# A change to a kernel

A Trainium2 kernel in raw Bass. Each change is traced through the code before it is run; then its result is given, and at the end why.

## The inputs

From the reference program:

~~~python
kernel_name = 'mk_gnn_ffn_d1_gnn_r8_481e9d'
~~~

The reference program's inputs, by name, type and shape:

~~~text
x: float32 [12500, 256]
src: int32 [200000]
dst: int32 [200000]
edge_weight: float32 [200000]
L0_gnn_W1: float32 [256, 256]
L0_gnn_b1: float32 [256]
L0_gnn_W2: float32 [256, 256]
L0_gnn_b2: float32 [256]
L0_ffn_W1: float32 [256, 1024]
L0_ffn_b1: float32 [1024]
L0_ffn_Wg: float32 [1024, 8]
L0_ffn_bg: float32 [8]
L0_ffn_Wd: float32 [8, 1024, 256]
L0_ffn_bd: float32 [8, 256]
~~~

## The kernel

This version passes the check below. Parts that the changes do not touch are left out, as marked.

~~~python
import concourse.bass as bass
from concourse import mybir
from contextlib import ExitStack
P = 128
def bass_gnn_then_routed_ffn(
    nc: bass.Bass,
    x: bass.AP,
    src: bass.AP,
    dst: bass.AP,
    edge_weight: bass.AP,
    gnn_W1: bass.AP,
    gnn_b1: bass.AP,
    gnn_W2: bass.AP,
    gnn_b2: bass.AP,
    ffn_W1: bass.AP,
    ffn_b1: bass.AP,
    ffn_Wg: bass.AP,
    ffn_bg: bass.AP,
    ffn_Wd: bass.AP,
    ffn_bd: bass.AP,
    out: bass.AP,
):
    f32, i32, i16 = mybir.dt.float32, mybir.dt.int32, mybir.dt.int16
    ALU, ACT, AX = mybir.AluOpType, mybir.ActivationFunctionType, mybir.AxisListType
    N, C = x.shape
    E = dst.shape[0]
    HID = ffn_W1.shape[1]
    NX = ffn_Wg.shape[1]
    KC = C // P
    KH = HID // P
    T = 4
    GE = T * P
    W = 96
    SLOTS = 8
    HALF = SLOTS // 2
    ITERS = -(-E // (GE * SLOTS))
    NG = ITERS * SLOTS
    NH = NG // HALF
    NB = -(-N // P)
# ... lines 40 to 46 stand in the diff
    HA = (NB - LATE) // 2
    CLEAR = AGG * 17 // 32
    GCH = -(-NG // P)
    AHEAD = 4
    TBL = NG + AHEAD * HALF
    FULL_ROWS = E // GE
    LAST_EDGES = E - FULL_ROWS * GE
    FIRST_GATHERS = [max(1, -(-(E - (NG - 1 - u) * GE) // P)) if E < (NG - u) * GE else T for u in range(HALF)]
    FEWER = [T - n for n in FIRST_GATHERS] + [0] * HALF
    BODY = (GCH - 1) * P
    TAILG = NG - BODY
    NT = NB + NX - 1
    QB = 4
    RING = 2 * QB
    LB = 7
    PAY = HID + C
    FAR = float(NT * P)
    PG = P + NX
    PERB = 512 // PG
    FUSED = 2 * PERB
    EPS = 1e-5
    PACK = 14
    KWIN = (N - 1) // W
    LNT = 7
    LNR = LNT * P
    LNC = NB // LNT
    RAWI = LNC // 2 + 1
    LNSHORT = LNC * LNR - N
    assert NH - 1 + LEAD >= NB and LATE + 2 * HA == NB
    assert SLOTS == 2 * HALF and HALF == 4 and NB < 256 and NPAD < (1 << PACK)
    assert NB % (2 * LB) == 0 and C + (KH - FUSED) * P <= 512 and 0 < TAILG <= 32 and FULL_ROWS > BODY
# ... lines 78 to 84 left out
    with ctx:
# ... lines 86 to 91 left out
        aggT = sb("aggT", [P, KC, AGG])
# ... lines 93 to 97 left out
        S = sb("S", [P, HALF, T, W])
# ... lines 99 to 103 left out
        wg1 = sb("wg1", [P, KC, C])
        wg2 = sb("wg2", [P, KC, C])
        w1 = sb("w1", [P, KC, HID])
        identg = sb("identg", [P, KH, PG])
        b1col = sb("b1col", [P, KH])
        brow = sb("brow", [P, 2 * C + NX])
        zb = sb("zb", [P, C])
        ident = sb("ident", [P, P])
        flip = sb("flip", [P, P])
        ones = sb("ones", [P, P])
        upto = sb("upto", [P, P])
        zeros = sb("zeros", [P, KC, P])
        stage = sb("stage", [P, KC, P])
# ... lines 117 to 119 left out
        HT = work[:, 0:HID].rearrange("p (k n) -> p k n", k=KH)
        hid = work[:, HID:2 * HID].rearrange("p (k n) -> p k n", k=KH)
        payh = work[:, 2 * HID:3 * HID]
        w0 = 3 * HID
        xnT = work[:, w0:w0 + C].rearrange("p (k n) -> p k n", k=KC)
        xn2, x1, xb = (work[:, w0 + C * n:w0 + C * (n + 1)] for n in (1, 2, 3))
# ... lines 126 to 128 left out
        bstat = sb("bstat", [P, 6])
        bmv = sb("bmv", [P, 2])
        bstd = sb("bstd", [P, 2])
        lgpart = sb("lgpart", [P, 2, NX])
        LG = sb("LG", [P, NB + DEPTH + 1, NX])
        lgflat = LG[:, :, :].rearrange("p b e -> p (b e)")
        lg0 = 0
        def of_logits(*shape):
# ... lines 137 to 141 left out
            assert lg0 <= (NB + DEPTH + 1) * NX
# ... lines 143 to 171 left out
        def gate(n):
            return rflat[:, n * NB * NX:(n + 1) * NB * NX].rearrange("p (b e) -> p b e", e=NX)
        def per_node(n):
            return rflat[:, 7 * NB * NX + n * NB:7 * NB * NX + (n + 1) * NB]
        wdk = flat[:, 0:NX * KH * C].rearrange("p (k xc) -> p k xc", k=KH)
        o1 = NX * KH * C
# ... lines 178 to 186 left out
        HTx = work[:, 0:2 * HID].rearrange("p (b k n) -> p b k n", b=2, k=KH)
        assert KC == 2 and max(o3 + QB * PAY, o4 + NRING * LB * NT) <= KC * AGG and 6 * RW + 8 * GCH <= KC * AGG
        assert 8 * GCH * P <= 16 * C and 7 * NB * NX + 16 * NB <= SLOTS * T * C
        pA = ps("pA", [P, 2, 512])
        pZ = ps("pZ", [P, 512])
        pT = ps("pT", [P, 512])
        pB = ps("pB", [P, 1024])
        pC = ps("pC", [P, 1024])
        pOV = pZ[:, C:C + KC * W]
# ... lines 196 to 199 left out
        pLG = pZ[:, C + KC * W:C + KC * W + NX]
        def group_sum(u):
            at = u % 2 * C
            return pA[:, u // 2, at:at + KC * W]
# ... lines 204 to 250 left out
        s_elu = [sem(f"elu_ready_{l}") for l in range(2)]
        s_free = [sem(f"elu_store_done_{l}") for l in range(2)]
# ... lines 253 to 255 left out
        s_xb = sem("x_block_loaded")
        s_tick = sem("dve_tick_step")
        s_var2 = sem("block_variance_ready")
        s_std2 = sem("block_std_ready")
        s_xn2 = sem("block_normalised")
        s_xT = sem("block_transposed")
        s_xTc = sem("block_transpose_copied")
        s_hT = sem("hidden_ready")
        s_hb = sem("hidden_biased")
        s_gelu = sem("hidden_activated")
        s_log = sem("logits_ready")
        s_lgp = sem("logits_parts_ready")
        s_lg = sem("logits_copied")
# ... lines 269 to 273 left out
        s_dlog = sem("logits_less_max_ready")
        s_gexp = sem("gate_exp_ready")
        s_oh = sem("choice_ready")
        s_rank = sem("ranks_ready")
# ... lines 278 to 309 left out
        class Steps:
            def __init__(self, eng, semaphore):
                self.eng, self.sem, self.base, self.n = eng, semaphore, 0, 0
            def then(self, ins, own=False):
                self.n += 1
                ins.then_inc(self.sem, 1)
                (hold if own else need)(self.eng, self.sem, self.base + self.n)
        def within(value, low, high):
            return nc.s_assert_within(value, low, high, skip_runtime_bounds_check_because=
                                      "windows end at the group's largest dst, which is below the number of nodes")
# ... lines 320 to 326 left out
        def flows(k, j):
            return not isinstance(j, int) or j - k < NB
# ... lines 329 to 341 left out
        def _(sp):
# ... lines 343 to 358 left out
            for to, frm in ((wg1, gnn_W1), (wg2, gnn_W2), (w1, ffn_W1),
                            (identg[:, :, P:PG], ffn_Wg)):
                sp.dma_start(to[:, :, :], frm.rearrange("(k p) n -> p k n", p=P)).then_inc(s_w, 16)
            for at, frm in ((0, gnn_b1), (C, gnn_b2), (2 * C, ffn_bg)):
                n = frm.shape[0]
                sp.dma_start(brow[:, at:at + n], frm.rearrange("(a n) -> a n", a=1).to_broadcast([P, n]))\
                  .then_inc(s_w, 16)
            with nc.allow_non_contiguous_dma(reason="1024 bias values, once"):
                sp.dma_start(b1col[:, :], ffn_b1.rearrange("(k p) -> p k", p=P)).then_inc(s_w, 16)
            sp.sem_inc(s_free[0], 1)
            sp.wait_ge(s_elu[0], 2)
            sp.sem_inc(s_free[0], 1)
            with sp.Fori(0, NB) as b:
                sp.wait_ge(s_elu[0], b + 3)
                sp.dma_start(h1_d[block_of(b), :], hout).then_inc(s_h1st, 16)
                sp.wait_ge(s_h1st, 16 * (b + 1))
                sp.sem_inc(s_free[0], 1)
            sp.sem_inc(s_free[1], 1)
            sp.sem_inc(s_payfree, 1)
            sp.wait_ge(s_elu[1], 1)
            def load_x(j):
                if isinstance(j, int) and j == 0:
                    sp.dma_start(xb[0:LAST, :], x[(NB - 1) * P:N, :]).then_inc(s_xb, 16)
                else:
                    sp.dma_start(xb, x[block_of(j), :]).then_inc(s_xb, 16)
            load_x(0)
            def blocks_io(j, load=None, x1_rows=True, hidden_rows=True):
                if x1_rows or load is not None:
                    sp.wait_ge(s_elu[1], j + 2)
                if load is not None:
                    load()
                if x1_rows:
                    sp.dma_start(pay_d[block_of(j - 1), HID:PAY], x1).then_inc(s_x1st, 16)
                    sp.wait_ge(s_x1st, 16 * j)
                sp.sem_inc(s_free[1], 1)
                sp.wait_ge(s_payc, j + 2)
                if hidden_rows:
                    sp.dma_start(pay_d[block_of(j - DEPTH), 0:HID], payh).then_inc(s_payst, 16)
                    sp.wait_ge(s_payst, 16 * (j - DEPTH + 1))
                sp.sem_inc(s_payfree, 1)
            for j in range(DEPTH):
                blocks_io(j, lambda: load_x(j), x1_rows=j > 0, hidden_rows=False)
            with sp.Fori(DEPTH, NB) as j:
                blocks_io(j, lambda: load_x(j))
            for j in range(NB, NB + DEPTH):
                blocks_io(j, x1_rows=j == NB)
            sp.wait_ge(s_stage[1], NB + 1)
            for k in range(KH):
                sp.dma_start(wdk[:, k, :].rearrange("p (x c) -> p x c", x=NX),
                             ffn_Wd[:, k * P:(k + 1) * P, :].rearrange("x p c -> p x c")).then_inc(s_wd, 16)
            sp.dma_start(bd, ffn_bd.rearrange("x (a c) -> a (x c)", a=1).to_broadcast([P, NX * C])).then_inc(s_wd, 16)
# ... lines 410 to 415 left out
        def _(pool):
# ... lines 417 to 419 left out
            pool.memset(ones[:, :], 1.0).then_inc(s_const, 1)
            pool.memset(zeros[:, :, :], 0.0).then_inc(s_const, 1)
            pool.wait_ge(s_const, 2)
            pool.affine_select(out=ident[:, :], in_=ones[:, :], compare_op=ALU.is_equal, fill=0.0, base=0,
                               pattern=[[-1, P]], channel_multiplier=1).then_inc(s_const, 1)
            pool.affine_select(out=flip[:, :], in_=ones[:, :], compare_op=ALU.is_equal, fill=0.0, base=-(P - 1),
# ... lines 426 to 499 left out
        def _(act):
            def copy_table(n):
# ... lines 502 to 505 left out
                act.activation((tsrc, twgt, tdst)[n // GCH][:, :, at:at + cnt],
                               pB[:, (n % 2) * 512:(n % 2 + 1) * 512].rearrange("p (t g) -> p t g", t=T)[:, :, 0:cnt],
                               ACT.Copy).then_inc(s_tcopied, 1)
            act.wait_ge(s_const, 2)
            act.activation(aggT[:, 1, CLEAR:], zeros[:, 0, 0:1].to_broadcast([P, AGG - CLEAR]), ACT.Copy)\
               .then_inc(s_aggclear, 1)
            for n in range(3 * GCH):
                copy_table(n)
            act.wait_ge(s_const, NCONST)
            act.wait_ge(s_grow, 1)
            act.wait_ge(s_tcopied, 3 * GCH)
            act.activation(aggT[:, 0, :], zeros[:, 0, 0:1].to_broadcast([P, AGG]), ACT.Copy).then_inc(s_aggclear, 1)
            def stage_block(layer, j, h):
                act.wait_ge(s_add[layer], HALF * h + HALF)
                hold(act, s_z[layer], j + 1)
                act.activation(stage[:, :, :], aggT[:, :, block_of(j)],
                               ACT.Copy).then_inc(s_stage[layer], 1)
            def exponent(layer, j):
                act.wait_ge(s_zb[layer], j + 2)
                act.wait_ge(s_elu[layer], j + 1)
                act.activation(zneg[:, :], zb[:, :], ACT.Relu, scale=-1.0).then_inc(s_zneg[layer], 1)
                act.wait_ge(s_zneg[layer], j + 1)
                act.activation(zexp[:, :], zneg[:, :], ACT.Exp, scale=-1.0).then_inc(s_zexp[layer], 1)
            def tick1(j, h):
                if flows(0, j):
                    stage_block(0, j, h)
                exponent(0, j)
                if flows(0, j):
                    hold(act, s_stage[0], j + 2)
                    act.activation(aggT[:, :, block_of(j)], zeros[:, :, :], ACT.Copy).then_inc(s_blkclear, 1)
            def tick2(j, h):
                if flows(0, j):
# ... lines 538 to 556 stand in the diff
                at = c * LNR - ((c + 3) >> 4) * LNSHORT - ((c + 2) >> 4) * LNR
                return bass.ds(at if isinstance(c, int) else nc.s_assert_within(
                    at, 0, N - LNR, skip_runtime_bounds_check_because="the last chunk ends at the last row"), LNR)
            def load_chunk(c, buf):
                act.dma_start(xc[buf], x[chunk_rows(c), :].rearrange("(p t) f -> p t f", t=LNT)).then_inc(s_xin, 16)
            def row_root(pair, s):
                act.wait_ge(s_var, pair + 1)
                act.activation(std[:, s:s + 2, :], mv[:, s:s + 2, :, 1], ACT.Sqrt, bias=epsc[:, :]).then_inc(s_std, 1)
            def row_normalise(pair, s):
                act.wait_ge(s_nmr, pair + 1)
                for n in range(2):
                    for t in range(T):
                        last = act.activation(rows[:, s + n, t, :], rows[:, s + n, t, :], ACT.Identity,
                                              bias=nmr[:, s + n, t:t + 1], scale=rstd[:, s + n, t:t + 1])
                    last.then_inc(s_na, 1)
            def chunk_root(c):
                act.wait_ge(s_xvar, c + 1)
                act.activation(xstd[:, :], xmv[:, :, 1], ACT.Sqrt, bias=epsc[:, :]).then_inc(s_xstd, 1)
            def chunk_normalise(c, buf):
                act.wait_ge(s_xnmr, c + 1)
                for t in range(LNT):
                    last = act.activation(xc[buf][:, t, :], xc[buf][:, t, :], ACT.Identity,
                                          bias=xnmr[:, t:t + 1], scale=xrstd[:, t:t + 1])
                last.then_inc(s_xna, 1)
            def chunk_store(c, buf):
                hold(act, s_xna, c + 1)
                act.dma_start(xn_d[chunk_rows(c), :].rearrange("(p t) f -> p t f", t=LNT), xc[buf])\
                   .then_inc(s_xst, 16)
            row_root(0, 0)
# ... lines 586 to 591 left out
            chunk_root(0)
            def raw_half(i, half, with_chunk):
                h = 2 * i + half
                ahead = (1 - half) * HALF
                if with_chunk:
                    hold(act, s_xst, 16 * h + 1)
                    load_chunk(h + 1, 1 - half)
                row_root(2 * h + 2, ahead)
                row_normalise(2 * h + 2, ahead)
                if with_chunk:
                    chunk_normalise(h, half)
                    chunk_store(h, half)
                    chunk_root(h + 1)
                row_root(2 * h + 3, ahead + 2)
                row_normalise(2 * h + 3, ahead + 2)
            with act.Fori(0, LNC // 2) as i:
                for half in range(2):
                    raw_half(i, half, True)
            for half in range(2):
                raw_half(RAWI - 1, half, False)
            act.wait_ge(s_xin, 16 * (LNC + 1))
            act.preload_act_table(ACT.Exp)
            for layer in range(2):
                with act.Fori(0 if layer else RAWI, ITERS) as i:
                    for half in range(2):
                        h = 2 * i + half
                        _, start, end = half_flags(act, layer, h)
                        ticks(act, start, end, lambda j: (tick1, tick2)[layer](j, h))
                _, start, end = half_flags(act, layer, NH)
# ... lines 621 to 632 stand in the diff
            for c in range(NB // LB):
                n = c % NRING
                need(act, s_lmm, c - NRING + 1)
                act.wait_ge(s_in, c + 1)
                for k in range(LB):
                    last = act.activation(tile_is[:, n, k, :], in_tile[n][:, k, :], ACT.Copy,
                                          scale=NUM[:, c * LB + k:c * LB + k + 1])
                last.then_inc(s_tile, 1)
            act.wait_ge(s_gT, 1)
            act.activation(stage[0:NB, 0, :], pG, ACT.Copy).then_inc(s_gTc, 1)
            def copy_half(t, b2):
                act.wait_ge(s_eT, t + 1)
                act.wait_ge(s_y, t + 1)
                act.activation(HTx[:, b2, 0:KH // 2, :],
                               (pB, pC)[b2][:, 0:512].rearrange("p (k n) -> p k n", k=KH // 2),
                               ACT.Copy).then_inc(s_eTa, 1)
            with act.Fori(0, NT // 2) as i:
                for b2 in range(2):
                    copy_half(2 * i + b2, b2)
            copy_half(NT - 1, 0)
        @block.vector
        def _(dve):
            v = nc.vector
            tc = Steps(dve, s_tchain)
            tc.then(v.memset(epsc[:, :], EPS))
            v.memset(aggT[:, 1, 0:CLEAR], 0.0).then_inc(s_aggclear, 1)
            def stage_idx(layer, h, at):
                to = idx[:, bass.ds(at, 1), :, :].rearrange("p a g t -> p (a g) t")
                v.tensor_copy(to, tsrc[:, :, bass.ds(h * HALF, HALF)].rearrange("p t g -> p g t"))\
# ... lines 662 to 696 left out
            v.tensor_copy(identg[:, :, 0:P], ident[:, :].unsqueeze(1).to_broadcast([P, KH, P])).then_inc(s_const, 1)
# ... lines 698 to 706 left out
            def overflow(layer, g, base):
                ws, we = overflow_windows(dve, g)
                with dve.If(ws < we):
                    with dve.Fori(ws, we) as w:
# ... lines 711 to 721 left out
                        v.tensor_tensor(far, far, pOV.rearrange("p (k n) -> p k n", k=KC), ALU.add)\
# ... lines 723 to 740 left out
            def add_group(layer, h, u, base):
# ... lines 742 to 744 left out
                v.tensor_tensor(to, to, group_sum(u).rearrange("p (k n) -> p k n", k=KC), ALU.add)\
# ... lines 746 to 749 left out
            def row_statistics(pair, s, value):
                for n in range(2):
                    dve.wait_ge(s_gath[0][s + n], value - 16 * FEWER[s + n])
                    for t in range(T):
                        last = v.bn_stats(stats[:, s + n, t, :], rows[:, s + n, t, :])
                last.then_inc(s_st, 1)
                hold(dve, s_st, pair + 1)
                for n in range(2):
                    for t in range(T):
                        last = v.bn_aggr(mv[:, s + n, t, :], stats[:, s + n, t, :])
                last.then_inc(s_var, 1)
            def row_scales(pair, s):
                dve.wait_ge(s_std, pair + 1)
                v.reciprocal(rstd[:, s:s + 2, :], std[:, s:s + 2, :]).then_inc(s_rstd, 1)
                dve.wait_ge(s_rstd, pair + 1)
                v.scalar_tensor_tensor(out=nmr[:, s:s + 2, :], in0=mv[:, s:s + 2, :, 0], scalar=-1.0,
                                       in1=rstd[:, s:s + 2, :], op0=ALU.mult, op1=ALU.mult).then_inc(s_nmr, 1)
            def chunk_statistics(c, buf):
                dve.wait_ge(s_xin, 16 * (c + 1))
                for t in range(LNT):
                    last = v.bn_stats(xstats[:, t, :], xc[buf][:, t, :])
                last.then_inc(s_xs, 1)
                hold(dve, s_xs, c + 1)
                for t in range(LNT):
                    last = v.bn_aggr(xmv[:, t, :], xstats[:, t, :])
                last.then_inc(s_xvar, 1)
            def chunk_scales(c):
                dve.wait_ge(s_xstd, c + 1)
                v.reciprocal(xrstd[:, :], xstd[:, :]).then_inc(s_xrstd, 1)
                dve.wait_ge(s_xrstd, c + 1)
                v.scalar_tensor_tensor(out=xnmr[:, :], in0=xmv[:, :, 0], scalar=-1.0, in1=xrstd[:, :],
                                       op0=ALU.mult, op1=ALU.mult).then_inc(s_xnmr, 1)
            def z_biased(layer, j):
# ... lines 783 to 788 stand in the diff
                dve.wait_ge(s_zneg[layer], j + 1)
                v.tensor_scalar(zb[:, :], zb[:, :], 0.0, None, ALU.max).then_inc(s_eln[layer], 1)
                if layer == 0:
                    dve.wait_ge(s_free[0], j + 1)
                dve.wait_ge(s_eln[layer], j + 1)
                dve.wait_ge(s_zexp[layer], j + 2)
                return v.scalar_tensor_tensor(out=to, in0=zexp[:, :], scalar=-1.0, in1=zb[:, :],
                                              op0=ALU.add, op1=ALU.add)
            def tick1(j):
                z_biased(0, j)
                elu(0, j, hout).then_inc(s_elu[0], 1)
            bc = Steps(dve, s_tick)
            def logits_before(j):
                dve.wait_ge(s_payc, j + 1)
                dve.wait_ge(s_log, j + 1)
                v.tensor_reduce(lgpart[:, 0, :], pF[:, :, :, P:PG].rearrange("p b c e -> p e b c"),
                                axis=AX.XY, op=ALU.add)
                v.tensor_tensor(lgpart[:, 1, :], pLG, brow[:, 2 * C:2 * C + NX], ALU.add).then_inc(s_lgp, 1)
# ... lines 807 to 843 stand in the diff
            dve.wait_ge(s_grow, 1)
            LOr, HIr, NVf, INC, STA = grow(1, i32), grow(0), grow(2), grow(3), grow(4)
            tc.then(v.tensor_copy(LOr[:, 0:NG], pROW[0]))
            tc.then(v.tensor_copy(NVf[:, 0:NG], pROW[1]))
            tc.then(v.tensor_scalar(HIr[:, 0:NG], NVf[:, 0:NG], float(W), float(W - 1), ALU.mult, ALU.add))
            tc.then(v.tensor_tensor(HIr[:, 0:NG], HIr[:, 0:NG], pROW[0], ALU.add))
            tc.then(v.tensor_scalar(HIr[:, 0:NG], HIr[:, 0:NG], float(N - 1), None, ALU.min))
            tc.then(v.tensor_tensor_scan(INC[:, 0:NG], NVf[:, 0:NG], NVf[:, 0:NG], 0.0, ALU.add, ALU.bypass))
            tc.then(v.tensor_tensor(STA[:, 0:NG], INC[:, 0:NG], NVf[:, 0:NG], ALU.subtract))
            for r, frm in ((0, STA), (1, INC)):
                tc.then(v.tensor_copy(wins[0:1, :, r], frm[:, 0:NG]))
            LO4 = LOr[:, 0:NG].rearrange("o (h g) -> o h g", g=HALF)
            for r in range(2):
                pair = regs[0:1, 0:NH, 1 + r]
                tc.then(v.tensor_scalar(pair, LO4[:, :, 2 * r + 1], PACK, None, ALU.logical_shift_left))
                tc.then(v.tensor_tensor(pair, pair, LO4[:, :, 2 * r], ALU.bitwise_or))
            A, B, R = grow(5), grow(6), grow(7, i32)
            FL = grow(2)
            FLX = (grow(1), grow(2))
            A1 = grow(7)
            tc.then(v.memset(work[0:1, 5 * GCH * P:7 * GCH * P], -float(P)))
            tc.then(v.tensor_reduce(A[:, 0:NH], HIr[:, 0:NG].rearrange("o (h g) -> o h g", g=HALF),
                                    axis=AX.X, op=ALU.max))
            d = 1
            while d <= NH:
                tc.then(v.tensor_tensor(B[:, 0:NH + 1], A[:, 0:NH + 1], A[:, d:d + NH + 1], ALU.max))
                A, B, d = B, A, 2 * d
            tc.then(v.tensor_copy(R[:, 0:NH], A[:, 1:NH + 1]))
            tc.then(v.tensor_scalar(R[:, 0:NH], R[:, 0:NH], 7, None, ALU.arith_shift_right))
            tc.then(v.tensor_copy(A[:, 0:NH], R[:, 0:NH]))
            tc.then(v.tensor_scalar(A[:, 0:NH], A[:, 0:NH], -1.0, float(NB - 1), ALU.mult, ALU.add))
            row_scales(0, 0)
            tc.then(v.tensor_scalar(B[:, 0:NH], tnum[0:1, 0:NH], float(LEAD), None, ALU.add))
            tc.then(v.tensor_tensor(A[:, 0:NH], A[:, 0:NH], B[:, 0:NH], ALU.min))
            tc.then(v.tensor_scalar(A1[:, 0:NH], tnum[0:1, 0:NH], 2.0, -4.0 * (RAWI - 1), ALU.mult, ALU.add))
# ... lines 879 to 885 left out
            for word, ends, to in ((0, A1, 3), (1, A, 0)):
                F = FLX[word]
                tc.then(v.tensor_tensor(F[:, 1:NH + 1], F[:, 1:NH + 1], ends[:, 0:NH], ALU.add))
                tc.then(v.scalar_tensor_tensor(out=F[:, 2:NH + 1], in0=ends[:, 0:NH - 1], scalar=256.0,
                                               in1=F[:, 2:NH + 1], op0=ALU.mult, op1=ALU.add))
# ... lines 891 to 894 left out
            v.memset(bmv[:, :], 1.0).then_inc(s_regs, 1)
            for sm in (s_zb[0], s_zb[1], s_xn2, s_hb, s_elu[0], s_elu[1], s_var2, s_xTc, s_lg):
# ... lines 897 to 900 left out
            for layer in range(2):
# ... lines 902 to 940 left out
                def add_half(i, half, later):
# ... lines 942 to 945 left out
                    ticks(dve, start, end, (tick1, tick2)[layer])
# ... lines 947 to 959 left out
                ticks(dve, start, end, (tick1, tick2)[layer])
# ... lines 961 to 963 left out
            DLg, EXg, SCg, OHg, CNTg, INCg, PLg = (gate(n) for n in range(7))
            MXg, EMg, SMg, RSg, GATEg, SMXg, VAL, ATg, FARV, PLACE, TIL, LAN, NUM = (per_node(n) for n in range(13))
            PLi, TLi = (per_node(n).bitcast(i32) for n in (13, 14))
            EARLY, LAST_ONES, ALL = slice(LATE, NB), slice(0, LATE), slice(0, NB)
            def wide(a, b):
                return a[:, b].unsqueeze(2).to_broadcast([P, b.stop - b.start, NX])
            def across(a, b):
                return a.unsqueeze(1).to_broadcast([P, b.stop - b.start, NX])
            def less_max(b):
                gc.then(v.tensor_reduce(MXg[:, b], LG[:, b, :], axis=AX.X, op=ALU.max))
                v.tensor_tensor(DLg[:, b, :], LG[:, b, :], wide(MXg, b), ALU.subtract).then_inc(s_dlog, 1)
            def largest(b):
                gc.then(v.tensor_reduce(EMg[:, b], EXg[:, b, :], axis=AX.X, op=ALU.max))
                gc.then(v.tensor_tensor(SCg[:, b, :], EXg[:, b, :], wide(EMg, b), ALU.is_equal))
            def preferred(b):
                gc.then(v.tensor_tensor(SCg[:, b, :], SCg[:, b, :], across(prefer[:, :], b), ALU.mult))
                gc.then(v.tensor_reduce(SMXg[:, b], SCg[:, b, :], axis=AX.X, op=ALU.max))
            def one_choice(b):
                gc.then(v.tensor_tensor(SCg[:, b, :], SCg[:, b, :], wide(SMXg, b), ALU.is_equal))
            def valid_choice(b):
                v.tensor_tensor(OHg[:, b, :], SCg[:, b, :], wide(VAL, b), ALU.mult).then_inc(s_oh, 1)
            def gate_sums(b):
                gc.then(v.tensor_reduce(SMg[:, b], EXg[:, b, :], axis=AX.X, op=ALU.add))
                gc.then(v.reciprocal(RSg[:, b], SMg[:, b]))
            def running(experts, b):
                for e in experts:
                    last = v.tensor_tensor_scan(INCg[:, b, e], CNTg[:, b, e], CNTg[:, b, e], 0.0, ALU.add, ALU.bypass)
                gc.then(last)
            def chosen_places(b):
                gc.then(v.tensor_tensor(PLg[:, b, :], PLg[:, b, :], OHg[:, b, :], ALU.mult))
# ... lines 994 to 1011 stand in the diff
                                     pA[:, n, 0:HA * NX].rearrange("p (b e) -> p b e", e=NX))
            last.then_inc(s_cnt, 1)
            dve.wait_ge(s_cnt, 1)
            running(range(0, 5), EARLY)
            logits_before(NB + DEPTH)
            dve.wait_ge(s_lg, NB + DEPTH + 2)
            less_max(LAST_ONES)
            running(range(5, NX), EARLY)
            dve.wait_ge(s_gexp, 2)
            largest(LAST_ONES)
            preferred(LAST_ONES)
            one_choice(LAST_ONES)
            valid_choice(LAST_ONES)
            dve.wait_ge(s_rank, 2)
            for n in range(2):
                b = slice(LATE + n * HA, LATE + (n + 1) * HA)
                last = v.tensor_tensor(PLg[:, b, :], INCg[:, b, :],
                                       pA[:, n, 0:HA * NX].rearrange("p (b e) -> p b e", e=NX), ALU.add)
            gc.then(last)
            chosen_places(EARLY)
            dve.wait_ge(s_rank, 3)
            late_counts, late_ranks = (p[:, 0:LATE * NX].rearrange("p (b e) -> p b e", e=NX) for p in (pC, pB))
            gc.then(v.tensor_copy(CNTg[:, 0:LATE, :], late_counts))
            gc.then(v.tensor_tensor(CNTg[:, 0, :], CNTg[:, 0, :], INCg[:, NB - 1, :], ALU.add))
            running(range(NX), LAST_ONES)
            n_e, tiles, ends, starts, first = (zexp[:, 8 * n:8 * n + NX] for n in range(5))
            ti, tj = (zexp[:, 8 * n:8 * n + NX].bitcast(i32) for n in (5, 6))
            assert NX == 8
            gc.then(v.tensor_scalar(n_e, INCg[:, LATE - 1, :], float(P - 1), None, ALU.add))
# ... lines 1041 to 1043 left out
            gc.then(v.tensor_tensor_scan(ends, tiles, tiles, 0.0, ALU.add, ALU.bypass))
            gc.then(v.tensor_tensor(starts, ends, tiles, ALU.subtract))
            gc.then(v.tensor_scalar(first, starts, float(P), None, ALU.mult))
            gc.then(v.tensor_tensor(PLg[:, 0:LATE, :], INCg[:, 0:LATE, :], late_ranks, ALU.add))
            chosen_places(LAST_ONES)
            gc.then(v.tensor_tensor(PLg, OHg, across(first, ALL), ALU.mult))
            gc.then(v.tensor_reduce(PLACE, PLg, axis=AX.X, op=ALU.add))
            gc.then(v.tensor_tensor(PLACE, PLACE, ATg, ALU.add))
            gc.then(v.tensor_tensor(PLACE, PLACE, FARV, ALU.add))
# ... lines 1053 to 1055 left out
            gc.then(v.scalar_tensor_tensor(out=LAN, in0=TIL, scalar=-float(P), in1=PLACE,
                                           op0=ALU.mult, op1=ALU.add))
            for c in range(NB // LB):
# ... lines 1059 to 1061 left out
                def blocks(a, width):
                    return a[:, c * LB:c * LB + LB].unsqueeze(2).to_broadcast([P, LB, width])
                v.tensor_tensor(in_tile[n], tnum[:, :].unsqueeze(1).to_broadcast([P, LB, NT]),
                                blocks(TIL, NT), ALU.is_equal).then_inc(s_in, 1)
                v.tensor_tensor(lane_is[:, n, :, :], iota_p[:, :].unsqueeze(1).to_broadcast([P, LB, P]),
                                blocks(LAN, P), ALU.is_equal).then_inc(s_lane, 1)
                if c == 1:
                    gate_sums(LAST_ONES)
# ... lines 1070 to 1072 left out
            et.then(v.tensor_scalar(lists[:, :], pL, float(N), None, ALU.add))
# ... lines 1074 to 1080 left out
            for e in range(1, NX):
                et.then(v.tensor_scalar(tmp, tnum[0:1, :], starts[:, e:e + 1], None, ALU.is_ge))
                et.then(v.tensor_tensor(ex, ex, tmp, ALU.add))
            v.tensor_scalar(etab[0:1, :], ex, float(C), None, ALU.mult).then_inc(s_etr, 1)
            dve.wait_ge(s_wd, 16 * (KH + 1))
            dve.wait_ge(s_etr, 1)
            def copy_half(t, b2):
                dve.wait_ge(s_eT, t + 1)
                v.tensor_copy(HTx[:, b2, KH // 2:KH, :],
                              (pB, pC)[b2][:, 512:1024].rearrange("p (k n) -> p k n", k=KH // 2)).then_inc(s_eTd, 1)
            def output(t, q, nth):
                ec = dve.value_load(etab[0:1, bass.ds(t, 1)], min_val=0, max_val=(NX - 1) * C)
                dve.wait_ge(s_y, t + 3)
                v.tensor_tensor(obuf[:, q, :], pA[:, q % 2, 0:C], bd[:, bass.ds(ec, C)], ALU.add).then_inc(s_yb, 1)
                dve.wait_ge(s_gg[q], 16 * nth)
                dve.wait_ge(s_yb, t + 1)
                v.scalar_tensor_tensor(out=obuf[:, q, :], in0=obuf[:, q, :], scalar=gates[:, q:q + 1],
                                       in1=payx[:, q, HID:PAY], op0=ALU.mult, op1=ALU.add).then_inc(s_o, 1)
# ... lines 1099 to 1110 left out
        def _(pe):
            mm = nc.tensor.matmul
# ... lines 1113 to 1115 left out
            def transposed(n, rowtable, c):
                cnt = P if c < GCH - 1 else TAILG
                need(pe, s_tcopied, n - 1)
                for t in range(T):
                    at = (n % 2) * 512 + t * P
                    last = nc.tensor.transpose(pB[:, at:at + cnt], rowtable[0:cnt, c, t * P:(t + 1) * P],
# ... lines 1122 to 1129 left out
            for c in range(GCH):
                pe.wait_ge(s_rel, c + 1)
                transposed(2 * GCH + c, rrel, c)
            pe.wait_ge(s_gvec, 1)
            for c in range(GCH):
                cnt = P if c < GCH - 1 else TAILG
                at = NG - c * P - cnt
                for to, vector in zip(pROW, (gvec(0), gvec(3))):
                    last = mm(to[:, at:at + cnt], vector[0:cnt, c:c + 1], flip[0:cnt, P - cnt:P],
                              start=True, stop=True)
            last.then_inc(s_grow, 1)
            pe.wait_ge(s_tcopied, 3 * GCH)
            pe.wait_ge(s_regs, 1)
            pe.wait_ge(s_const, NCONST)
            for sm in (s_xT, s_hT, s_z[0], s_z[1], s_log, s_hback):
                pe.sem_inc(sm, 1)
            pe.sem_inc(s_y, 2)
            def products(slot, Sx, to, semaphore):
                for k in range(KC):
                    for t in range(T):
                        last = mm(to[:, k * W:(k + 1) * W], rows[:, slot, t, k * P:(k + 1) * P], Sx[:, t, :],
                                  start=(t == 0), stop=(t == T - 1))
                last.then_inc(semaphore, 1)
            def z_part(layer, j):
                wg = (wg1, wg2)[layer]
                pe.wait_ge(s_stage[layer], j + 2)
                pe.wait_ge(s_zb[layer], j + 2)
                for k in range(KC):
                    last = mm(pZ[:, 0:C], stage[:, k, :], wg[:, k, :], start=(k == 0), stop=(k == KC - 1))
# ... lines 1159 to 1173 stand in the diff
                last.then_inc(s_hback, 1)
                if flows(1, j):
                    pe.wait_ge(s_zb[1], j + 2)
# ... lines 1177 to 1192 stand in the diff
                        last = nc.tensor.transpose(pT[:, k * P:(k + 1) * P], xn2[:, k * P:(k + 1) * P], ident[:, :])
                    last.then_inc(s_xT, 1)
            def rows_ready(layer, i, h, u, half, raw):
                if raw:
                    pe.wait_ge(s_na, HALF * h + u + 1)
                else:
                    pe.wait_ge(s_gath[layer][half * HALF + u], (i + 1) * (16 * T) - 16 * FEWER[half * HALF + u])
            def half_of(layer, i, half, raw, tick):
                h = 2 * i + half
                ovf, start, end = half_flags(pe, layer, h)
                with pe.If(ovf > 0):
                    for u in range(HALF):
                        ws, we = overflow_windows(pe, HALF * h + u)
                        with pe.If(ws < we):
                            with pe.Fori(ws, we) as w:
                                rows_ready(layer, i, h, u, half, raw)
                                pe.wait_ge(s_ovS[layer], w + 1)
                                products(half * HALF + u, Sov, pOV, s_ovmm[layer])
                            pe.wait_ge(s_ovadd[layer], we)
                for u in range(HALF):
                    g = HALF * h + u
                    rows_ready(layer, i, h, u, half, raw)
                    pe.wait_ge(s_S[layer], g + 1)
                    if u % 2 == 0:
                        pe.wait_ge(s_add[layer], g + 2)
                    products(half * HALF + u, S[:, u, :, :], group_sum(u), s_mm[layer])
                if not raw:
                    ticks(pe, start, end, tick)
            pe.wait_ge(s_w, 8 * 16)
            with pe.Fori(0, RAWI) as i:
                for half in range(2):
                    half_of(0, i, half, True, None)
            pe.wait_ge(s_na, HALF * (2 * RAWI + 1))
            for layer, tick in ((0, tick1), (1, tick2)):
                with pe.Fori(0 if layer else RAWI, ITERS) as i:
                    for half in range(2):
                        half_of(layer, i, half, False, tick)
                _, start, end = half_flags(pe, layer, NH)
                ticks(pe, start, end, tick)
            def early(what, n):
                b = slice(LATE + n * HA, LATE + (n + 1) * HA)
                return mm(pA[:, n, 0:HA * NX], what[:, :], gate(3)[:, b, :].rearrange("p b e -> p (b e)"),
                          start=True, stop=True)
            def late(to, what):
                return mm(to[:, 0:LATE * NX], what[:, :], gate(3)[:, 0:LATE, :].rearrange("p b e -> p (b e)"),
# ... lines 1238 to 1255 stand in the diff
            for c in range(NB // LB):
                n = c % NRING
                pe.wait_ge(s_tile, c + 1)
                pe.wait_ge(s_lane, c + 1)
                for k in range(LB):
                    last = mm(pL, lane_is[:, n, k, :], tile_is[:, n, k, :],
                              start=(c == 0 and k == 0), stop=(c == NB // LB - 1 and k == LB - 1))
                last.then_inc(s_lmm, 1)
            pe.wait_ge(s_gfin, 1)
            nc.tensor.transpose(pG, per_node(4), ident[:, :]).then_inc(s_gT, 1)
            pe.wait_ge(s_wd, 16 * (KH + 1))
            pe.wait_ge(s_etr, 1)
            def transpose_tile(i, q):
                pe.wait_ge(s_pg[q], 16 * (i + 1))
                for m in range(KH):
                    last = nc.tensor.transpose((pB, pC)[q % 2][:, m * P:(m + 1) * P],
                                               payx[:, q, m * P:(m + 1) * P], ident[:, :])
                last.then_inc(s_eT, 1)
            def expert(t, q):
                ec = pe.value_load(etab[0:1, bass.ds(t, 1)], min_val=0, max_val=(NX - 1) * C)
                pe.wait_ge(s_o, t + 1)
                pe.wait_ge(s_eTa, t + 1)
                pe.wait_ge(s_eTd, t + 1)
                for m in range(KH):
                    last = mm(pA[:, q % 2, 0:C], HTx[:, q % 2, m, :], wdk[:, m, bass.ds(ec, C)],
                              start=(m == 0), stop=(m == KH - 1))
                last.then_inc(s_y, 1)
            transpose_tile(0, 0)
            with pe.Fori(0, NT // QB) as i:
# ... lines 1285 to 1306 left out
~~~

## The check

Each version is built for the chip and then run in the instruction-level simulator with its race detector on. The run must end, and the outputs must be finite and agree with the reference within bounds. A version can fail by a data race, a semaphore race, a deadlock, NaN or inf, wrong values, a read of memory that it has not written, or a refusal by the build. The simulator fills memory that was never written with NaN and refuses most reads of bytes that still belong to an earlier tile.

## Change 1, to the kernel above

~~~diff
--- before.py
+++ after.py
@@ -40,7 +40,7 @@
     LAST = N - (NB - 1) * P
     NPAD = NB * P
     LEAD = 3
-    DEPTH = 5
+    DEPTH = 3
     AGG = NPAD + W
     LATE = DEPTH + 1
     NRING = 3
@@ -538,19 +538,20 @@
                     stage_block(1, j, h)
                 if flows(1, j):
                     exponent(1, j)
-                if flows(2, j):
-                    act.wait_ge(s_var2, j + 1)
+                act.wait_ge(s_hb, j + 2)
+                act.wait_ge(s_log, j + 1)
+                act.activation(HT, hid, ACT.Gelu).then_inc(s_gelu, 1)
+                if flows(1, j):
+                    act.wait_ge(s_var2, j + 2)
                     act.wait_ge(s_xn2, j + 1)
                     act.activation(bstd[:, 0:1], bmv[:, 1:2], ACT.Sqrt, bias=epsc[:, :]).then_inc(s_std2, 1)
+                if not flows(2, j):
+                    act.preload_act_table(ACT.Exp)
                 act.wait_ge(s_hback, j + 2)
                 act.wait_ge(s_payfree, j + 1)
                 act.activation(payh[:, 0:FUSED * P].rearrange("p (b c n) -> p b c n", b=2, n=P), pF[:, :, :, 0:P],
                                ACT.Copy)
                 act.activation(payh[:, FUSED * P:], pT[:, C:C + (KH - FUSED) * P], ACT.Copy).then_inc(s_payc, 1)
-                if flows(4, j):
-                    act.wait_ge(s_hb, j + 2)
-                    act.wait_ge(s_log, j + 2)
-                    act.activation(HT, hid, ACT.Gelu).then_inc(s_gelu, 1)
             for sm in (s_stage[0], s_zexp[0], s_stage[1], s_zexp[1], s_std2, s_gelu, s_payc):
                 act.sem_inc(sm, 1)
             def chunk_rows(c):
@@ -621,12 +622,11 @@
                 ticks(act, start, end, lambda j: (tick1, tick2)[layer](j, NH))
                 if layer == 0:
                     tick1(NB, None)
-            act.wait_ge(s_dlog, 1)
-            act.activation(gate(1)[:, LATE:, :], gate(0)[:, LATE:, :], ACT.Exp).then_inc(s_gexp, 1)
             for j in range(NB, NB + DEPTH):
                 tick2(j, None)
-                if j == NB + DEPTH - 2:
-                    act.preload_act_table(ACT.Exp)
+                if j == NB:
+                    act.wait_ge(s_dlog, 1)
+                    act.activation(gate(1)[:, LATE:, :], gate(0)[:, LATE:, :], ACT.Exp).then_inc(s_gexp, 1)
             act.wait_ge(s_dlog, 2)
             act.activation(gate(1)[:, 0:LATE, :], gate(0)[:, 0:LATE, :], ACT.Exp).then_inc(s_gexp, 1)
             NUM = per_node(12)
@@ -783,6 +783,8 @@
                 dve.wait_ge(s_z[layer], j + 1)
                 dve.wait_ge(s_zexp[layer], j + 1)
                 dve.wait_ge(s_elu[layer], j + 1)
+                if layer:
+                    dve.wait_ge(s_log, j + 1)
                 v.tensor_tensor(zb[:, :], pZ[:, 0:C], brow[:, layer * C:(layer + 1) * C], ALU.add)\
                  .then_inc(s_zb[layer], 1)
             def elu(layer, j, to):
@@ -807,37 +809,31 @@
                 dve.wait_ge(s_lgp, j + 1)
                 v.tensor_tensor(LG[:, bass.ds(j * -1 + (NB + DEPTH), 1), :].rearrange("p b e -> p (b e)"), lgpart[:, 0, :],
                                 lgpart[:, 1, :], ALU.add).then_inc(s_lg, 1)
-            def tick2(j, between=None):
+            def tick2(j):
                 bc.base, bc.n = 3 * j, 0
                 if flows(1, j):
                     z_biased(1, j)
                 logits_before(j)
-                if between:
-                    between()
-                if flows(3, j):
+                dve.wait_ge(s_hT, j + 1)
+                dve.wait_ge(s_gelu, j + 1)
+                v.tensor_tensor(hid, pB[:, :].rearrange("p (k n) -> p k n", k=KH),
+                                b1col[:, :].unsqueeze(2).to_broadcast([P, KH, P]), ALU.add).then_inc(s_hb, 1)
+                if flows(2, j):
                     dve.wait_ge(s_xT, j + 1)
-                    dve.wait_ge(s_hT, j + 1)
                     v.tensor_copy(xnT, pT[:, 0:C].rearrange("p (k n) -> p k n", k=KC)).then_inc(s_xTc, 1)
-                if flows(4, j):
-                    dve.wait_ge(s_hT, j + 1)
-                    dve.wait_ge(s_gelu, j + 1)
-                    v.tensor_tensor(hid, pB[:, :].rearrange("p (k n) -> p k n", k=KH),
-                                    b1col[:, :].unsqueeze(2).to_broadcast([P, KH, P]), ALU.add).then_inc(s_hb, 1)
                 if flows(1, j):
                     bc.then(elu(1, j, zb[:, :]))
-                if flows(2, j):
+                    dve.wait_ge(s_xb, 16 * (j + 1))
+                    dve.wait_ge(s_free[1], j + 1)
+                    dve.wait_ge(s_xn2, j + 1)
+                    v.tensor_tensor(x1, zb[:, :], xb, ALU.add).then_inc(s_elu[1], 1)
+                    dve.wait_ge(s_elu[1], j + 2)
+                    bc.then(v.bn_stats(bstat[:, :], x1), own=True)
+                    v.bn_aggr(bmv[:, :], bstat[:, :]).then_inc(s_var2, 1)
                     dve.wait_ge(s_std2, j + 2)
                     bc.then(v.reciprocal(bstd[:, 1:2], bstd[:, 0:1]))
                     dve.wait_ge(s_xT, j + 1)
                     v.tensor_scalar(xn2, x1, bmv[:, 0:1], bstd[:, 1:2], ALU.subtract, ALU.mult).then_inc(s_xn2, 1)
-                if flows(1, j):
-                    dve.wait_ge(s_xb, 16 * (j + 1))
-                    dve.wait_ge(s_free[1], j + 1)
-                    dve.wait_ge(s_xn2, j + 2)
-                    v.tensor_tensor(x1, zb[:, :], xb, ALU.add).then_inc(s_elu[1], 1)
-                    dve.wait_ge(s_elu[1], j + 2)
-                    bc.then(v.bn_stats(bstat[:, :], x1), own=True)
-                    v.bn_aggr(bmv[:, :], bstat[:, :]).then_inc(s_var2, 1)
             for u in range(HALF):
                 build_S(0, u, u)
             row_statistics(0, 0, 16 * T)
@@ -994,18 +990,19 @@
                 gc.then(v.tensor_reduce(ATg[:, b], PLg[:, b, :], axis=AX.X, op=ALU.add))
             dve.wait_ge(s_lg, NB + 1)
             dve.wait_ge(s_mm[1], NG + SLOTS)
+            tick2(NB)
             less_max(EARLY)
             gc.then(v.tensor_scalar(VAL, node[:, :], float(N), None, ALU.is_lt))
             gc.then(v.tensor_scalar(FARV, VAL, -FAR, FAR, ALU.mult, ALU.add))
             gc.then(v.tensor_scalar(NUM, node[:, :], -float(N), None, ALU.add))
-            tick2(NB)
+            tick2(NB + 1)
             dve.wait_ge(s_gexp, 1)
-            tick2(NB + 1, lambda: largest(EARLY))
+            largest(EARLY)
             preferred(EARLY)
-            tick2(NB + 2, lambda: one_choice(EARLY))
+            tick2(NB + 2)
+            one_choice(EARLY)
             valid_choice(EARLY)
-            tick2(NB + 3, lambda: gate_sums(EARLY))
-            tick2(NB + 4)
+            gate_sums(EARLY)
             dve.wait_ge(s_rank, 1)
             for n in range(2):
                 last = v.tensor_copy(CNTg[:, LATE + n * HA:LATE + (n + 1) * HA, :],
@@ -1159,15 +1156,27 @@
                 last.then_inc(s_z[layer], 1)
             def tick1(j):
                 z_part(0, j)
+            def hidden(part):
+                for m in part:
+                    for k in range(KC):
+                        last = mm(pB[:, m * P:(m + 1) * P], w1[:, k, m * P:(m + 1) * P], xnT[:, k, :],
+                                  start=(k == 0), stop=(k == KC - 1))
+                return last
             def tick2(j):
-                if flows(4, j - 1):
-                    pe.wait_ge(s_gelu, j + 1)
+                pe.wait_ge(s_lg, j + 2)
+                if flows(0, j):
+                    z_part(1, j)
+                split = KH // 2 if flows(1, j) else KH
+                if flows(2, j):
+                    pe.wait_ge(s_xTc, j + 2)
+                    pe.wait_ge(s_hb, j + 2)
+                    last = hidden(range(split))
+                    if split == KH:
+                        last.then_inc(s_hT, 1)
+                pe.wait_ge(s_gelu, j + 2)
                 pe.wait_ge(s_payc, j + 1)
-                pe.wait_ge(s_lg, j + 2)
                 for m in range(FUSED):
                     mm(pF[:, m // PERB, m % PERB, :], HT[:, m, :], identg[:, m, :], start=True, stop=True)
-                if flows(3, j):
-                    pe.wait_ge(s_xTc, j + 2)
                 for m in range(FUSED, KH):
                     at = C + (m - FUSED) * P
                     last = nc.tensor.transpose(pT[:, at:at + P], HT[:, m, :], ident[:, :])
@@ -1177,16 +1186,9 @@
                 for m in range(FUSED, KH):
                     last = mm(pLG, HT[:, m, :], identg[:, m, P:PG], start=(m == FUSED), stop=(m == KH - 1))
                 last.then_inc(s_log, 1)
-                if flows(3, j):
-                    pe.wait_ge(s_hb, j + 2)
-                    for m in range(KH):
-                        for k in range(KC):
-                            last = mm(pB[:, m * P:(m + 1) * P], w1[:, k, m * P:(m + 1) * P], xnT[:, k, :],
-                                      start=(k == 0), stop=(k == KC - 1))
-                    last.then_inc(s_hT, 1)
-                if flows(0, j):
-                    z_part(1, j)
-                if flows(2, j):
+                if flows(2, j) and split < KH:
+                    hidden(range(split, KH)).then_inc(s_hT, 1)
+                if flows(1, j):
                     pe.wait_ge(s_xn2, j + 2)
                     pe.wait_ge(s_payc, j + 2)
                     for k in range(KC):
@@ -1238,18 +1240,17 @@
                           start=True, stop=True)
             for j in range(NB, NB + DEPTH):
                 tick2(j)
-                if j == NB + DEPTH - 2:
-                    pe.wait_ge(s_oh, 1)
-                    for n in range(2):
-                        last = early(ones, n)
-                    last.then_inc(s_rank, 1)
+            pe.wait_ge(s_oh, 1)
+            for n in range(2):
+                last = early(ones, n)
+            last.then_inc(s_rank, 1)
             pe.wait_ge(s_cnt, 1)
             for n in range(2):
                 last = early(upto, n)
             last.then_inc(s_rank, 1)
             pe.wait_ge(s_oh, 2)
             pe.wait_ge(s_payc, NB + DEPTH + 1)
-            pe.wait_ge(s_hb, NB + 5)
+            pe.wait_ge(s_hb, NB + DEPTH + 1)
             late(pB, upto)
             late(pC, ones).then_inc(s_rank, 1)
             pe.wait_ge(s_xTc, NB + 3)
~~~

### Trace

1. Hunks in order.
 - `DEPTH` 5 to 3, so `LATE` 6 to 4. `HA`, the LG size, the SP loops and the store index follow.
 - ACT `tick2`: Gelu moves before the Sqrt and the payh copies and runs every tick. Sqrt waits `s_var2 >= j+2`.
 - ACT tail: the early Exp moves after tick NB.
 - DVE `z_biased`: new wait on `s_log` for layer 1.
 - DVE `tick2`: hid every tick, then xnT, elu, x1, bn, reciprocal, xn2.
 - DVE tail: three ticks, reordered.
 - PE `tick2`: z_part moves first, and hidden is split in two around the fused matmuls. Touches pZ, pB, pC/pF, pT.
 - PE tail: `early(ones)` after the ticks, and `s_hb` now `NB+DEPTH+1`.

2. Shapes. "1024 bias values" gives HID 1024 and KH 8. KC is 2, so C is 256. With NX 8, PG is 136, PERB 3 and FUSED 6. NB is a multiple of 14 and NPAD < 16384, so NB is at most 126. `LATE + 2*HA == NB` holds with both even. HA*NX is at most 61*8 = 488, inside a 512-column bank. LG loses 16 columns. Whether `lg0 <= (NB + DEPTH + 1) * NX` still holds depends on omitted lines, so nothing is concluded from it.

3. Does depth 3 match the pipeline? In tick j DVE biases the z of block j-1, makes x1 and xn2, and PE transposes xn2. In tick j+1 DVE copies xnT and PE runs hidden. In tick j+2 hid, Gelu, hback and payh follow. So payh in tick j holds block j-3, and SP stores `block_of(j - DEPTH)`. They agree. Logits of block b are copied in tick b+4 at LG index NB+3-(b+4) = NB-1-b, the same mapping as before. EARLY starts at index 4, and tick NB-1 writes index 4, so `s_lg >= NB+1` covers EARLY. `logits_before(NB+3)` writes index 0.

4. Counts. Seeds of 1: s_lg, s_log, s_hT, s_gelu, s_hb, s_xTc, s_xT, s_xn2, s_var2, s_std2, s_payc, s_hback. hid and Gelu run in ticks 0..NB+2, so s_hb ends at NB+4 = `NB + DEPTH + 1`. xnT runs while `flows(2, j)`, ticks 0..NB+1, so s_xTc ends at NB+3, the unchanged tail wait. s_hT is raised in the same NB+2 ticks, and DVE tick NB+2 asks NB+3: exact. s_xT is raised while `flows(1, j)`, up to tick NB, reaching NB+2, which DVE tick NB+1 asks. s_var2 and s_std2 reach j+2 inside tick j. `bc` has three steps per tick (elu, bn_stats, reciprocal), matching `3 * j`.

5. Can tick 0 deadlock? DVE: z_biased needs `s_log >= 1`, seeded. `logits_before(0)` needs payc 1 and log 1. hid needs hT 1 and gelu 1. xnT needs xT 1. elu needs ACT's zneg and zexp, which ACT issues before waiting for `s_hb >= 2`. ACT then runs Gelu with log 1, and waits for var2 2, which DVE gives without PE. Sqrt releases xn2. PE waits lg 2, zb 2, stage 2, xTc 2, hb 2, gelu 2, all available, and raises s_hback to 2. ACT then finishes payc 2, and PE's last wait (xn2 2, payc 2) is met. Each wait points to the previous tick or to an instruction that does not depend back. A middle tick j has the same shape. SP gives `s_free[1]` before it waits for payc of the same j, so x1 is not blocked either.

6. Tail. DVE runs tick NB, then less_max raises s_dlog. ACT does tick NB, waits dlog 1, and runs Exp. DVE tick NB+1 needs ACT tick NB+1, which follows that Exp; dlog was already raised. `largest` waits gexp 1. s_oh follows tick NB+2, and PE waits it after its three ticks. In tick NB+1 PE has split = KH and raises s_hT at once; in NB+2 it runs no hidden. No cycle appears. x1 is stored at j == NB only, and the later SP calls skip the s_elu wait.

7. pZ bank: z_part now precedes pLG. Could DVE read z while PE writes pLG in the same bank? s_z rises first, so without more the read in z_biased(j+1) would overlap. The Trainium skill's PSUM page makes that a collision whatever the columns. The new `dve.wait_ge(s_log, j + 1)` in tick j+1 asks j+2, PE's tick-j logits. pLG's start flag clears bits only, so z data survives. In the other direction, PE's `s_lg >= j+2` puts z_part after DVE's pLG read, and `s_zb` after its z read. Overflow products in pOV are fenced by `s_ovS` and `s_ovadd`, on a PE queue whose matmuls complete in order as the skill's TensorE page states.

8. pB and xnT. hid reads pB after hT j+1, which the second half of hidden raises; PE rewrites pB after `s_hb >= j+2`. DVE overwrites xnT only after that same hT wait, so the delayed second half is finished with it. Each m group opens and closes before the next begins, so no accumulation is broken by the split.

9. pT and pF. hback writes pT after xTc j+2 (DVE's read) and payc j+1 (ACT's earlier read). xT writes after payc j+2. DVE's next pT read needs xT, hence follows ACT's. In tick NB+2 the xTc wait is absent, but DVE reads no pT then. pF is written after lg j+2 and payc j+1, and DVE reads it after payc.

10. SBUF. Gelu overwrites HT after `s_log >= j+1`, the last HT reader. PE reads HT after gelu j+2. hid is rewritten after gelu j+1. bstd is protected by `s_xn2 >= j+1`; bmv is rewritten after the previous std2 wait. xn2 waits xT j+1, and its bmv read is covered by the std2 chain. x1 waits free and xn2 j+1, and bn_stats waits its completion. zb is next written after s_elu j+1. At tick 0 x1 is now written before xn2 reads it.

11. Final matmuls: `late(pB)` follows hb NB+4, and `late(pC)` follows oh 2, after the last logits read. zexp scratch is used after the last elu. The Exp preload only affects the table; Gelu of tick NB+2 precedes it.

12. No fault was found. The riskiest new access is the z read from pZ beside the pLG matmuls, closed by the new s_log wait. Residual doubt lies in omitted lines, such as the LG carve-up. The forecast is a pass.

Verdict before the run: it passes the check (chance of passing: 87 in 100).

### Result

The version passed the check. It also gave the right result on a Trainium2 chip.

## Why change 1 passed

A near version failed with a data race:

~~~text
PsumBankConflict: PSUM bank conflict (core 0): PE WRITE(pZ) and the earlier DVE READ(pZ) both use PSUM bank 2, partitions 0-31, and nothing orders them: the earlier instruction is DVE instruction #3322 and engine PE is only synchronized with DVE instructions through #3320.
Prior Instruction I-12862 : DVE TensorTensor out=[dt.float32@lgpart_set+8:[[16, 128], [1, 8]]] in=[dt.float32@pZ_set+448:[[512, 128], [1, 8]], dt.float32@brow_set+512:[[520, 128], [1, 8]]] op=AluOpType.add  update:S[logits_parts_ready]++1
[cut]
~~~

From that version to this one:

~~~diff
--- before.py
+++ after.py
@@ -1164,4 +1164,5 @@
                 return last
             def tick2(j):
+                pe.wait_ge(s_lg, j + 2)
                 if flows(0, j):
                     z_part(1, j)
@@ -1175,5 +1176,4 @@
                 pe.wait_ge(s_gelu, j + 2)
                 pe.wait_ge(s_payc, j + 1)
-                pe.wait_ge(s_lg, j + 2)
                 for m in range(FUSED):
                     mm(pF[:, m // PERB, m % PERB, :], HT[:, m, :], identg[:, m, :], start=True, stop=True)
~~~

The risky place is the `pZ` bank. PE's `tick2` now runs `z_part(1, j)` first, and its matmuls write `pZ[:, 0:C]`. DVE's `logits_before(j)` reads `pLG`, columns 448 to 455 of the same 2 KiB bank.

`z_part`'s own `pe.wait_ge(s_zb[layer], j + 2)` covers only DVE's z read, which precedes `logits_before`. What closes the gap is `pe.wait_ge(s_lg, j + 2)` at the head of `tick2`. With its seed of 1, `s_lg` reaches j+2 in DVE's tick j, by an add that first waits for `s_lgp`, the semaphore the `pLG` read raises.

The near version had that same wait only after `z_part`. Its message names the pair: a PE write of `pZ` against the TensorTensor reading `pZ_set+448` and raising `logits_parts_ready`. PE was synchronized through #3320, not the reader #3322.

Before the change, `z_part` stood after the `s_lg` wait, so the order already held.

The deciding rule is the PSUM page's: two engines in one bank and quadrant collide whatever the columns. The message enforces it. In the opposite direction, `dve.wait_ge(s_log, j + 1)` keeps the z read behind the `pLG` matmuls.

The trace in hindsight. Step 7 decided it: it names the `s_lg` wait that the near version had too late.

Step 6 has one false clause: "DVE tick NB+1 needs ACT tick NB+1". That tick asks `s_gelu` and `s_payc` for NB+2, and ACT's tick NB supplies both (seed 1 plus NB+1 ticks); the `s_std2` wait is skipped there because `flows(1, NB+1)` is false. The absence of a cycle still holds.

The LG bound in step 2, the `pF` placement behind steps 9 and 11, and part of the overflow fence in step 7 rest on left-out lines. The pass settles the LG bound, since the build asserts it.

To carry over. When matmuls move earlier on PE, check every other engine's reads in the destination's whole PSUM bank, including other columns, and confirm that the wait ordering those reads still stands before the moved matmuls.
